# A change to a kernel

A Trainium2 kernel in raw Bass. Each change is traced through the code before it is run; then its result is given, and at the end why.

## The inputs

From the reference program:

~~~python
kernel_name = 'mk_flamingo_gated_d2_seqx_r4_c5b442'
~~~

The reference program's inputs, by name, type and shape:

~~~text
x: float32 [32, 256, 256]
ctx_1024: float32 [32, 77, 256]
g_xattn: float32 [2]
g_ffn: float32 [2]
L0_xattn_wq: float32 [256, 256]
L0_xattn_bq: float32 [256]
L0_xattn_wk: float32 [256, 256]
L0_xattn_bk: float32 [256]
L0_xattn_wv: float32 [256, 256]
L0_xattn_bv: float32 [256]
L0_xattn_wo: float32 [256, 256]
L0_xattn_bo: float32 [256]
L0_ffn_gate_weight: float32 [16, 256]
L0_ffn_We_gate: float32 [16, 256, 128]
L0_ffn_We_up: float32 [16, 256, 128]
L0_ffn_We_down: float32 [16, 128, 256]
L0_ffn_Ws_gate: float32 [256, 256]
L0_ffn_Ws_up: float32 [256, 256]
L0_ffn_Ws_down: float32 [256, 256]
L1_xattn_Wq: float32 [256, 256]
L1_xattn_Wk: float32 [256, 256]
L1_xattn_Wv: float32 [256, 256]
L1_xattn_Wo: float32 [256, 256]
L1_ffn_w1: float32 [1024, 256]
L1_ffn_conv_w: float32 [1024, 1, 3]
L1_ffn_conv_b: float32 [1024]
L1_ffn_w2: float32 [256, 1024]
~~~

## The kernel

This version passes the check below. Parts that the changes do not touch are left out, as marked.

~~~python
from contextlib import ExitStack
import numpy as np
import concourse.bass as bass
from concourse import mybir
F32 = mybir.dt.float32
F16 = mybir.dt.float16
F32R = mybir.dt.float32r
I32 = mybir.dt.int32
U32 = mybir.dt.uint32
ALU = mybir.AluOpType
ACT = mybir.ActivationFunctionType
AX = mybir.AxisListType
P = 128
BATCH, SEQ, D, CTX = 32, 256, 256, 77
# ... lines 15 to 23 left out
TPB = SEQ // P
TILES = BATCH * TPB
E, TOPK, INTER = 16, 2, 128
INTER_S = 256
HID = 1024
HC = HID // P
PAIRS = TILES * P * TOPK
MT_TILES = ((PAIRS - E) // P + E + 1) // 2 * 2
EPS = 1e-5
MAGIC = 12582912.0
OFF16 = 1536.0
# ... lines 35 to 66 left out
def repeat(ap, dims):
    return bass.AP(ap.tensor, ap.offset, [list(ap.ap[0])] + [list(d) for d in dims])
def build(nc, a, out):
    ctx = ExitStack()
    with ctx:
        def sb(name, shape, dt=F32):
            return ctx.enter_context(nc.sbuf_tensor(name, shape, dt))
# ... lines 74 to 79 left out
        def const(name):
            c, n = CONST[name]
            return cst[:, c:c + n]
        ident = const("ident")
        ones = const("ones")
        ident16 = sb("ident16", [P, P], F16)
# ... lines 86 to 89 left out
        tg = sb("tg", [P, 4])
        carrier = sb("carrier", [P, 1])
        carrier2 = sb("carrier2", [P, 1])
        half_neg = sb("half_neg", [P, TPB])
        w_att = sb("w_att", [P, 4, 2, D])
        w_gate = sb("w_gate", [P, 2, E])
        stat_m = sb("stat_m", [P, TILES, 1])
        stat_r = sb("stat_r", [P, TILES, 1])
        top = sb("top", [P, TILES, TOPK])
        pos = sb("pos", [P, TOPK, TILES])
# ... lines 100 to 112 stand in the diff
            name = name if isinstance(name, str) else name[0]
            if name not in s:
                s[name] = sem(name)
            return s[name]
        def wait(eng, name, value):
            if isinstance(value, int) and value <= 0:
                return
            if not isinstance(name, str) and name[1] == 1:
                value = value + PER_LAYER[name[0]]
            eng.wait_ge(S(name), value)
# ... lines 123 to 125 left out
        PER_LAYER.update((n, BATCH) for n in ("var", "rstd", "xn", "xnT_mm", "xnT", "k_mm", "kTh", "kTl", "kBh", "kBl", "v_mm", "vB",
                                              "q_mm", "qh", "ql", "mxT_mm", "mxT", "oT_mm", "oT", "proj", "x_out"))
# ... lines 128 to 134 left out
        def wait_alone(eng, name, value):
            wait(eng, name, value)
            if eng is nc.gpsimd:
                eng.tensor_tensor(carrier2[:], half_neg[:, 0:1], half_neg[:, 0:1], ALU.add)
            else:
                eng.memset(carrier[:], 0.0)
        def slots(eng, n, body, unroll=2, tail=1):
            turns = n // unroll
            for i in range(unroll):
                body(i, i)
            with eng.Fori(1, turns - tail) as j:
                for u in range(unroll):
                    body(unroll * j + u, u)
            for i in range(n - tail * unroll, n):
                body(i, i % unroll)
        def staged(eng, n, unroll, stages):
            def body(j, u):
                for lead, f in stages:
                    if not isinstance(j, int) or 0 <= j + lead < n:
                        f(j + lead, (u + lead) % unroll)
            for j in range(-max(lead for lead, _ in stages), 0):
                body(j, j % unroll)
            slots(eng, n, body, unroll=unroll, tail=2)
        def nth(i, par, per, unroll=2):
            return (i - par + unroll) * (per // unroll)
        def last(i, n):
            return isinstance(i, int) and i == n - 1
        def early(i, n):
            return isinstance(i, int) and i < n
# ... lines 164 to 166 left out
        def _(sp):
            sp.dma_start(cst[:], a["consts"]).then_inc(S("const_in"), 16)
            sp.dma_start(head_rows_in[:], a["head_rows"]).then_inc(S("head_rows_in"), 16)
            sp.dma_start(bias[:], a["bias_T"]).then_inc(S("small_in"), 16)
            sp.dma_start(bo_row[:], bass.AP(a["bo"].tensor, 0, [[0, P], [1, D]])).then_inc(S("small_in"), 16)
# ... lines 172 to 177 stand in the diff
            act.wait_ge(S("small_in"), SMALL)
            act.activation(tg[:], gates[:], ACT.Tanh).then_inc(S("tanh"), 1)
        @part("vector")
        def _(dve):
            dve.wait_ge(S("const_in"), 16)
            dve.tensor_copy(ident16[:], ident).then_inc(S("ident16"), 1)
            dve.wait_ge(S("head_rows_in"), 16)
            dve.tensor_copy(minus_head[:], head_rows_in[:]).then_inc(S("ident16"), 1)
            dve.wait_ge(S("tanh"), 1)
            dve.tensor_scalar(bo_row[:], bo_row[:], tg[:, 0:1], None, ALU.mult).then_inc(S("bo_gated"), 1)
        @part("gpsimd")
        def _(pool):
            pool.memset(half_neg[:], -0.5).then_inc(S("half_neg"), 1)
            pool.memset(zeros[:], 0.0).then_inc(S("zeros"), 1)
# ... lines 192 to 195 left out
        def attention(L):
# ... lines 197 to 246 left out
            def _(sp):
                if L == 1:
                    wait(sp, ("proj", 0), BATCH)
                    for r in range(RING):
                        sp.wait_ge(S(f"y_out{r}"), 16 * MT_TILES // RING)
# ... lines 252 to 254 left out
                if L == 0:
                    sp.wait_ge(S("ident16"), 2)
                def load(i, par):
# ... lines 258 to 262 left out
                    if L == 0:
                        if not early(i, 2):
                            wait(sp, q("bn"), 2 * (i - 1))
                        sp.dma_start(x[:, bass.ds(TPB * i, TPB), :],
                                     a["x"].rearrange("(t p) d -> p t d", p=P)[:, bass.ds(TPB * i, TPB), :]
                                     ).then_inc(S(f"x_in{par}"), 16)
                    if L == 0:
                        if early(i, 1):
                            sp.wait_ge(S("zeros"), 1)
                            for u, n in enumerate(("Ws_gate", "Ws_up")):
                                sp.dma_start(w_sgu[:, :, u], a[n].rearrange("(k p) n -> p k n", p=P)
# ... lines 274 to 282 stand in the diff
                def maxima_T(i, par):
                    wait(pe, q("mx"), 8 * i + 8)
                    wait(pe, q("kTl"), i + 1)
                    if router and not early(i, 2):
                        wait(pe, "el", i - 1)
                    for t in range(TPB):
                        mm = pe.transpose(kb[:, 256 + t * P:256 + (t + 1) * P], mx[:, t, :], ident)
# ... lines 290 to 301 left out
                def project(i, par):
                    wait(pe, q("oT"), i + 1)
                    wait(pe, q("ql"), i + 2 if not last(i, BATCH) else i + 1)
# ... lines 305 to 309 left out
                def scores_T(i, par):
# ... lines 311 to 313 left out
                    for g in range(CH):
                        if g >= 2:
                            wait(pe, q("exp"), 5 * i + g - 1)
                        for u in range(2):
# ... lines 318 to 320 left out
                            high, low = (kb_[par][:, hf, c * P:(c + 1) * P] for kb_ in (kBh, kBl))
# ... lines 322 to 326 left out
                def project_kqv(i, par):
# ... lines 328 to 338 left out
                    if not early(i, 2):
                        wait(pe, q("x_out"), i - 1)
# ... lines 341 to 382 left out
                def router_T(i, par):
                    wait(pe, "xn2", i + 1)
                    wait(pe, q("xnT"), min(i + 3, BATCH) if isinstance(i, int) else i + 3)
# ... lines 386 to 390 left out
                def router_logits(i, par):
                    wait(pe, "x2T", i + 1)
                    wait(pe, q("kTl"), min(i + 3, BATCH) if isinstance(i, int) else i + 3)
# ... lines 394 to 416 left out
                if L == 1:
                    pe.wait_ge(S("ye"), MT_TILES)
# ... lines 419 to 427 left out
                def body(i, par):
                    maxima_T(i, par)
                    if not last(i, BATCH):
                        tokens_T(i + 1, 1 - par)
                    if not early(i, 1):
                        project(i - 1, 1 - par)
                    scores_T(i, par)
                    if not last(i, BATCH):
                        project_kqv(i + 1, 1 - par)
                    interleaved(i, par)
                    if router and not early(i, 1):
                        router_T(i - 1, 1 - par)
                        router_logits(i - 1, 1 - par)
                    output_T(i, par)
# ... lines 442 to 447 left out
            def _(act):
# ... lines 449 to 502 left out
                def router_exp(i):
# ... lines 504 to 506 left out
                    act.activation(el[:].rearrange("p a b -> p (a b)"), kb[:, 256:256 + TPB * E], ACT.Exp,
                                   scale=-1.0).then_inc(S("el"), 1)
                tokens_T(0)
                keys_queries(0, 0)
                def body(i, par):
                    maxima_T(i)
                    if not last(i, BATCH):
                        tokens_T(i + 1)
                    exps(i)
                    if not last(i, BATCH):
                        keys_queries(i + 1, 1 - par)
                    if router and not early(i, 1):
                        router_copy(i - 1)
                        router_exp(i - 1)
                    output_T(i)
# ... lines 522 to 526 left out
            def _(dve):
# ... lines 528 to 533 left out
                def stat(i, par):
# ... lines 535 to 560 left out
                def keys_queries(i, par):
                    wait(dve, q("kTh"), i + 1)
                    for hf in range(HALF):
                        o, h, r = kTl[:, hf, :], kTh[:, hf, :].bitcast(F32), kb[:, hf * CTX:(hf + 1) * CTX]
                        if L == 0:
                            ins = dve.scalar_tensor_tensor(o, r, bias[:, 1, hf:hf + 1], h, ALU.add, ALU.subtract)
                        else:
                            ins = dve.tensor_tensor(o, r, h, ALU.subtract)
                    ins.then_inc(S(q("kTl")), 1)
                    wait(dve, q("qh"), i + 1)
                    for hf in range(HALF):
                        o, h, r = ql[par][:, hf, :], qh[par][:, hf, :].bitcast(F32), pj[:, hf * SEQ:(hf + 1) * SEQ]
                        if L == 0:
                            ins = dve.scalar_tensor_tensor(o, r, bias[:, 0, hf:hf + 1], h, ALU.add, ALU.subtract)
                        else:
                            ins = dve.tensor_tensor(o, r, h, ALU.subtract)
# ... lines 577 to 582 left out
                def largest(i, n):
                    t, g = divmod(n, 4)
                    wait(dve, q("s_mm"), 8 * i + n + 1)
                    if n == 0 and not early(i, 1):
                        wait(dve, q("mxT_mm"), i)
                    dve.tensor_reduce(mx[:, t, 4 * g:4 * g + 4],
                                      sc[n % 2][:, 0:4 * CTX].rearrange("p (h k) -> p h k", h=4),
                                      AX.X, ALU.max).then_inc(S(q("mx")), 1)
# ... lines 591 to 599 left out
                def residual(i):
                    wait(dve, q("proj"), i + 1)
                    if L == 0:
                        wait(dve, "x_bias", i + 1)
                    for t in range(TPB):
                        ins = dve.scalar_tensor_tensor(tile(i, t), pj[:, t * D:(t + 1) * D], tg[:, L:L + 1], tile(i, t),
                                                       ALU.mult, ALU.add)
                    ins.then_inc(S(q("x_out")), 1)
# ... lines 608 to 624 left out
                    dve.tensor_copy(stat_m[:, bass.ds(TPB * i, TPB), :], mv2[:, :, 0:1]).then_inc(S("stat"), 1)
# ... lines 626 to 656 left out
                def body(i, par):
# ... lines 658 to 661 left out
                    ahead = not (isinstance(i, int) and i >= BATCH - 2)
# ... lines 663 to 686 left out
            def _(pool):
# ... lines 688 to 694 left out
                def rsqrt(i):
                    wait(pool, q("var"), i + 1)
                    pool.tensor_tensor(rstd[:], var[:], half_neg[:], ALU.pow).then_inc(S(q("rstd")), 1)
                def spread(i, par):
                    for src, dst, name in ((kTh, kBh, "kBh"), (kTl, kBl, "kBl")):
# ... lines 700 to 702 left out
                        for hf in range(HALF):
                            ins = pool.tensor_tensor(dst[par][:, hf, 0:ROWS].rearrange("p (h k) -> p h k", h=HH),
# ... lines 705 to 707 left out
                def add_bias(i):
                    wait(pool, q("xn"), i + 1)
                    xt = x[:, bass.ds(TPB * i, TPB), :]
# ... lines 711 to 715 left out
                def gather(i, par):
# ... lines 717 to 721 left out
                    for t in range(TPB):
                        for k in range(TOPK):
                            n = TOPK * t + k
                            pool.indirect_dma_start(
                                yg[par][:, n, :], None, slot_y[:],
                                bass.IndirectOffsetOnAxis(ap=idx[par][:, n:n + 1], axis=0)).then_inc(S(f"yg{par}"), 16)
# ... lines 728 to 739 left out
                def body(i, par):
                    if router and not early(i, 1):
                        wait(pool, "var2", i)
                        pool.tensor_tensor(rstd2[:], var2[:], half_neg[:], ALU.pow).then_inc(S("rstd2"), 1)
                    ahead = not (isinstance(i, int) and i >= BATCH - 2)
                    if ahead:
                        rsqrt(i + 2)
                        if L == 0:
                            add_bias(i + 2)
                    if not last(i, BATCH):
                        spread(i + 1, 1 - par)
                    if combine and ahead and not (isinstance(i, int) and i + 3 >= BATCH):
                        gather(i + 3, 1 - par)
# ... lines 753 to 761 left out
        both = rb("both", [P, TILES, E])
# ... lines 763 to 774 left out
        def _(pe):
            pe.wait_ge(S("both"), 1)
            for b in range(2):
                r = both[:].rearrange("p t e -> p (t e)")[:, 512 * b:512 * (b + 1)]
                pe.matmul(banks[b][:], ones, r, start=True, stop=True).then_inc(S("counts"), 1)
                pe.matmul(banks[2 + b][:], const("before"), r, start=True, stop=True).then_inc(S("counts"), 1)
        @part("vector")
        def _(dve):
            step = [0]
            def done(ins):
                step[0] += 1
                ins.then_inc(S("route"), 1)
                dve.wait_ge(S("route"), step[0])
            dve.wait_ge(S("hot"), TOPK * BATCH)
            dve.tensor_tensor(both[:], hot[:, 0], hot[:, 1], ALU.add).then_inc(S("both"), 1)
# ... lines 790 to 817 left out
            for b in range(2):
                o = other[:].rearrange("p t e -> p (t e)")[:, 512 * b:512 * (b + 1)]
                ins = dve.tensor_tensor(o, o, banks[2 + b][:], ALU.add)
# ... lines 821 to 845 left out
        def bk(par, n):
            return banks[4 * par + n]
        @part("gpsimd")
        def _(pool):
            pool.wait_ge(S("routed"), 1)
            pool.wait_ge(S("zero_out"), 16 * BATCH)
            def scatter(i, par):
                if not early(i, 2):
                    wait(pool, f"sent{par}", nth(i, par, 64) - 64)
                pool.tensor_copy(sidx[par][:].rearrange("p (t k) -> p k t", k=TOPK),
                                 slot[:, :, bass.ds(TPB * i, TPB)]).then_inc(S("sidx"), 1)
                wait(pool, "xb", i + 1)
                wait_alone(pool, "sidx", i + 1)
                for t in range(TPB):
                    for k in range(TOPK):
                        n = TOPK * t + k
                        pool.indirect_dma_start(slot_x[:], bass.IndirectOffsetOnAxis(ap=sidx[par][:, n:n + 1], axis=0),
                                                xb[par][:, t, :], None).then_inc(S(f"sent{par}"), 16)
# ... lines 864 to 869 stand in the diff
                    wait(dve, "xsT_mm", i - 1)
                for t in range(TPB):
                    xt = x[:, bass.ds(TPB * i + t, 1), :].rearrange("p a b -> p (a b)")
                    ins = dve.tensor_scalar(xb[par][:, t, :], xt, stat_m[:, bass.ds(TPB * i + t, 1), 0],
                                            stat_r[:, bass.ds(TPB * i + t, 1), 0], ALU.subtract, ALU.mult)
                ins.then_inc(S("xb"), 1)
            def gated(i, par):
# ... lines 877 to 880 left out
                dve.tensor_tensor(hs[par][:].rearrange("p k n -> p (k n)"), sg[par][:].rearrange("p k n -> p (k n)"),
                                  bk(par, 2)[:], ALU.mult).then_inc(S("hs"), 1)
            def residual(i, par):
                wait(dve, "sd_mm", i + 1)
                for t in range(TPB):
                    xt = x[:, bass.ds(TPB * i + t, 1), :].rearrange("p a b -> p (a b)")
                    ins = dve.scalar_tensor_tensor(xt, bk(par, 3)[:, t * D:(t + 1) * D], tg[:, 2:3], xt,
                                                   ALU.mult, ALU.add)
                ins.then_inc(S("xs_out"), 1)
# ... lines 890 to 896 stand in the diff
                residual(i, par)
                if not last(i, BATCH):
                    gated(i + 1, 1 - par)
            slots(dve, BATCH, body)
        @part("scalar")
        def _(act):
            act.wait_ge(S("routed"), 1)
            def half(i, par):
# ... lines 905 to 907 left out
                act.activation(xsT[par][:].rearrange("p k n -> p (k n)"), bk(par, 0)[:], ACT.Copy).then_inc(S("xsT"), 1)
# ... lines 909 to 911 left out
                act.activation(sg[par][:].rearrange("p k n -> p (k n)"), bk(par, 1)[:], ACT.Silu).then_inc(S("sg"), 1)
            slots(act, BATCH, half)
        @part("tensor")
        def _(pe):
# ... lines 916 to 936 left out
            def down(i, par):
# ... lines 938 to 940 left out
                for t in range(TPB):
                    for k in range(2):
                        mm = pe.matmul(bk(par, 3)[:, t * D:(t + 1) * D], hs[par][:, k, t * P:(t + 1) * P],
                                       w_sdn[:, k, :], start=k == 0, stop=k == 1)
# ... lines 945 to 950 stand in the diff
                    gate_up(i + 1, 1 - par)
                down(i, par)
            slots(pe, BATCH, body)
        @part("sync")
        def _(sp):
# ... lines 956 to 963 left out
            def load(j, r):
                if not early(j, RING):
                    wait(sp, "xeT_mm", j - RING + 1)
                sp.dma_start(xe[r][:], slot_x[bass.ds(j * P, P), :]).then_inc(S(f"xe{r}"), 16)
            def store(j, r):
                wait(sp, "ye", j + 1)
                sp.dma_start(slot_y[bass.ds(j * P, P), :], ye[r][:]).then_inc(S(f"y_out{r}"), 16)
            staged(sp, MT_TILES, RING, [(7, load), (0, store)])
        @part("tensor")
        def _(pe):
# ... lines 974 to 992 left out
            def turn_h(j, r):
# ... lines 994 to 996 left out
                pe.transpose(bk(r % 2, 3)[:, 0:P], he[r % 2][:], ident).then_inc(S("heT_mm"), 1)
# ... lines 998 to 1006 left out
        def _(act):
            def copy_x(j, r):
# ... lines 1009 to 1011 left out
                act.activation(xeT[r % 2][:].rearrange("p k n -> p (k n)"), bk(r % 2, 0)[:, 0:2 * P],
                               ACT.Copy).then_inc(S("xeT"), 1)
            def silu(j, r):
                wait(act, "gu_mm", j + 1)
                if not early(j, 2):
                    wait(act, "he", j - 1)
                act.activation(ge[r % 2][:], bk(r % 2, 1)[:, 0:INTER], ACT.Silu).then_inc(S("ge"), 1)
            staged(act, MT_TILES, RING, [(2, silu), (3, copy_x)])
        @part("vector")
        def _(dve):
            def gated(j, r):
# ... lines 1023 to 1025 left out
                dve.tensor_tensor(he[r % 2][:], ge[r % 2][:], bk(r % 2, 1)[:, INTER:2 * INTER],
                                  ALU.mult).then_inc(S("he"), 1)
            def copy_h(j, r):
# ... lines 1029 to 1031 left out
                dve.tensor_copy(heT[r % 2][:], bk(r % 2, 3)[:, 0:P]).then_inc(S("heT"), 1)
            def copy_y(j, r):
# ... lines 1034 to 1036 left out
                dve.tensor_copy(ye[r][:], bk(r % 2, 2)[:, 0:D]).then_inc(S("ye"), 1)
            staged(dve, MT_TILES, RING, [(2, gated), (1, copy_h), (0, copy_y)])
        rt.close()
        moe.close()
        att = ExitStack()
        attention(1)
        att.close()
# ... lines 1044 to 1080 stand in the diff
                             x[:, bass.ds(TPB * i, TPB), :]).then_inc(S("out"), 16)
            slots(sp, BATCH, store)
# ... lines 1083 to 1194 stand in the diff
                wait(act, "bsc", i + 1)
                if not early(i, 1):
                    wait(act, "q2T_mm", 2 * i)
                for t in range(TPB):
                    for b in range(2):
# ... lines 1200 to 1303 stand in the diff
            def run(eng, name=name):
                for f in programs[name]:
                    f(eng)
            engine(run)
def kernel(**inputs):
# ... lines 1309 to 1332 left out
    ins = {n: nc.dram_tensor("in_" + n, v.shape, mybir.dt.from_np(v.dtype), kind="ExternalInput").ap()
# ... lines 1334 to 1338 left out
~~~

## The check

Each version is built for the chip and then run in the instruction-level simulator with its race detector on. The run must end, and the outputs must be finite and agree with the reference within bounds. A version can fail by a data race, a semaphore race, a deadlock, NaN or inf, wrong values, a read of memory that it has not written, or a refusal by the build. The simulator fills memory that was never written with NaN and refuses most reads of bytes that still belong to an earlier tile. The race detector takes semaphore waits and drains, with what follows from them, as order. Queue order serves between TensorE's matmuls and transposes, except in the row-tile case below; on another engine it does not order a compute instruction's write after an earlier compute instruction's read, whatever the distance. It also counts as data races, when nothing orders them, two engines on one PSUM bank and 32-partition quadrant, reads included; two matmuls from different row tiles of one tiling mode into one bank and quadrant; and two Pool instructions in which different Q7 cores both read or both write the same 16 partitions, the cores being counted from each operand's start partition. A wait on an engine's compute instruction covers its earlier compute instructions. Most reads of SBUF or PSUM bytes last written under another tensor's name are refused, padding included.

## Change 1, to the kernel above

~~~diff
--- before.py
+++ after.py
@@ -100,13 +100,19 @@
         slot = sb("slot", [P, TOPK, TILES], I32)
         mix = sb("mix", [P, TOPK, TILES])
         expert_of = sb("expert_of", [1, MT_TILES], I32)
+        w1q = sb("w1q", [P, 2, HID], F32R)
+        w2q = sb("w2q", [P, HC, D], F16)
+        cw, cb = sb("cw", [P, HC, 3]), sb("cb", [P, HC])
+        wback = sb("wback", [P, 2])
         moe = ExitStack()
         def mb(name, shape, dt=F32):
             return moe.enter_context(nc.sbuf_tensor(name, shape, dt))
+        w1r, w2r = mb("w1r", [P, 2, HID]), mb("w2r", [P, HC, D])
+        wsum, wmean, wscale = mb("wsum", [P, 2]), mb("wmean", [P, 2]), mb("wscale", [P, 2])
         w_sgu = mb("w_sgu", [P, 2, 2, INTER_S])
         w_sdn = mb("w_sdn", [P, 2, D])
         hot = mb("hot", [P, TOPK, TILES, E])
-        zeros = mb("zeros", [P, MT_TILES * D // BATCH])
+        zeros = mb("zeros", [P, MT_TILES * D // BATCH // 2])
         banks = [ctx.enter_context(nc.psum_tensor(f"bank{i}", [P, 512], F32)) for i in range(8)]
         s = {}
         def S(name):
@@ -172,6 +178,8 @@
             sp.dma_start(gates[:, 0:2], bass.AP(a["g_xattn"].tensor, 0, [[0, P], [1, 2]])).then_inc(S("small_in"), 16)
             sp.dma_start(gates[:, 2:4], bass.AP(a["g_ffn"].tensor, 0, [[0, P], [1, 2]])).then_inc(S("small_in"), 16)
             sp.dma_start(w_gate[:], a["gate_wT"].rearrange("(k p) e -> p k e", p=P)).then_inc(S("small_in"), 16)
+            sp.dma_start(cw[:], a["conv_w"]).then_inc(S("ffn_in"), 16)
+            sp.dma_start(cb[:], a["conv_b"]).then_inc(S("ffn_in"), 16)
         SMALL = 5 * 16
         @part("scalar")
         def _(act):
@@ -274,9 +282,11 @@
                                              ).then_inc(S("moe_in"), 16)
                             sp.dma_start(w_sdn[:], a["Ws_down"].rearrange("(k p) n -> p k n", p=P)
                                          ).then_inc(S("moe_in"), 16)
+                            sp.dma_start(w1r[:], a["w1T"].rearrange("(k p) n -> p k n", p=P)).then_inc(S("ffn_in"), 16)
+                            sp.dma_start(w2r[:], a["w2T"].rearrange("(c p) n -> p c n", p=P)).then_inc(S("ffn_in"), 16)
                         rows = MT_TILES * D // BATCH
                         sp.dma_start(slot_x.rearrange("(p t) d -> p (t d)", p=P)[:, bass.ds(rows * i, rows)],
-                                     zeros[:]).then_inc(S("zero_out"), 16)
+                                     repeat(zeros[:], [[0, 2], [1, rows // 2]])).then_inc(S("zero_out"), 16)
                 slots(sp, BATCH, load)
             @part("tensor")
             def _(pe):
@@ -864,6 +874,28 @@
             slots(pool, BATCH, scatter)
         @part("vector")
         def _(dve):
+            def ternary_sums():
+                dve.wait_ge(S("ffn_in"), 64)
+                for n, r in enumerate((w1r, w2r)):
+                    dve.tensor_reduce(wsum[:, n:n + 1], r[:].rearrange("p a b -> p (a b)"), AX.X, ALU.add,
+                                      apply_absolute_value=True).then_inc(S("wsum"), 1)
+            def ternary_weights():
+                step = [0]
+                def done(ins):
+                    step[0] += 1
+                    ins.then_inc(S("prep"), 1)
+                    dve.wait_ge(S("prep"), step[0])
+                dve.wait_ge(S("wmean_mm"), 1)
+                dve.tensor_scalar(wmean[:], bk(0, 3)[:, 0:2], 1.0 / (D * HID), 1e-5, ALU.mult, ALU.max).then_inc(S("wmean"), 1)
+                dve.wait_ge(S("wmean"), 1)
+                done(dve.reciprocal(wscale[:], wmean[:]))
+                done(dve.tensor_copy(wback[:], wmean[:]))
+                done(dve.tensor_scalar(wback[:, 1:2], wback[:, 1:2], tg[:, 3:4], None, ALU.mult))
+                for n, (r, w) in enumerate(((w1r, w1q), (w2r, w2q))):
+                    r2, w2 = r[:].rearrange("p a b -> p (a b)"), w[:].rearrange("p a b -> p (a b)")
+                    done(dve.tensor_scalar(r2, r2, wscale[:, n:n + 1], MAGIC, ALU.mult, ALU.add))
+                    done(dve.tensor_scalar(r2, r2, MAGIC, 1.0, ALU.subtract, ALU.min))
+                    done(dve.tensor_scalar(w2, r2, -1.0, None, ALU.max))
             def norm(i, par):
                 if not early(i, 2):
                     wait(dve, f"sent{par}", nth(i, par, 64) - 64)
@@ -890,7 +922,9 @@
             dve.wait_ge(S("stat"), 2 * BATCH)
             norm(0, 0)
             norm(1, 1)
+            ternary_sums()
             gated(0, 0)
+            ternary_weights()
             def body(i, par):
                 if not (isinstance(i, int) and i >= BATCH - 2):
                     norm(i + 2, par)
@@ -945,6 +979,9 @@
                 mm.then_inc(S("sd_mm"), 1)
             turn(0, 0)
             gate_up(0, 0)
+            pe.wait_ge(S("wsum"), 2)
+            pe.matmul(bk(0, 3)[:, 0:2], ones, wsum[:], start=True, stop=True).then_inc(S("wmean_mm"), 1)
+            pe.wait_ge(S("wmean"), 1)
             def body(i, par):
                 if not last(i, BATCH):
                     turn(i + 1, 1 - par)
@@ -1044,37 +1081,27 @@
         fd = ExitStack()
         def fb(name, shape, dt=F32):
             return fd.enter_context(nc.sbuf_tensor(name, shape, dt))
-        w1r, w2r = fb("w1r", [P, 2, HID]), fb("w2r", [P, HC, D])
-        w1q, w2q = fb("w1q", [P, 2, HID], F16), fb("w2q", [P, HC, D], F16)
-        wsum, wmean, wscale = fb("wsum", [P, 2]), fb("wmean", [P, 2]), fb("wscale", [P, 2])
-        wback = fb("wback", [P, 2])
         ones16, moff16 = fb("ones16", [P, P], F16), fb("moff16", [P, P], F16)
-        off1 = fb("off1", [P, HC])
         w2sum = fb("w2sum", [P, D], F16)
-        cw, cb = fb("cw", [P, HC, 3]), fb("cb", [P, HC])
         dst_, dmv = fb("dst_", [P, TPB, 6]), fb("dmv", [P, TPB, 2])
         dvar, drstd = fb("dvar", [P, TPB]), fb("drstd", [P, TPB])
         dxn = [fb(f"dxn{i}", [P, TPB, D]) for i in (0, 1)]
-        am, asc, ainv = fb("am", [P, TPB]), [fb(f"asc{i}", [P, TPB]) for i in (0, 1)], fb("ainv", [P, TPB])
-        diag = [fb(f"diag{i}", [P, TPB, P]) for i in (0, 1)]
+        am = fb("am", [P, TPB])
+        asc, ainv = ([fb(f"{n}{i}", [P, TPB]) for i in (0, 1)] for n in ("asc", "ainv"))
         q1 = fb("q1", [P, TPB, D], F16)
-        q1T = [fb(f"q1T{i}", [P, 2, SEQ], F16) for i in (0, 1)]
-        inv_row = [fb(f"inv_row{i}", [P, SEQ]) for i in (0, 1)]
-        hsc = fb("hsc", [P, HC, SEQ + 2])
+        xq = fb("xq", [P, TPB, D])
+        xqh, xql = ([fb(f"{n}{i}", [P, 2, SEQ], F32R) for i in (0, 1)] for n in ("xqh", "xql"))
+        left = fb("left", [P, HC, SEQ])
         cv = [fb(f"cv{i}", [P, HC, SEQ]) for i in (0, 1)]
         bm, bm1 = fb("bm", [P, TPB, 2]), fb("bm1", [P, TPB])
         bsc, binv = fb("bsc", [P, TPB]), fb("binv", [P, TPB])
         q2 = fb("q2", [P, TPB, HID], F16)
         q2T = fb("q2T", [P, TPB, HC, P], F16)
+        h_bank = ((1, 2, 3, 1), (2, 3, 1, 2))
         def b16(n):
             return banks[n][:].bitcast(F16)
         @part("sync")
         def _(sp):
-            wait(sp, ("x_out", 1), BATCH)
-            sp.dma_start(w1r[:], a["w1T"].rearrange("(k p) n -> p k n", p=P)).then_inc(S("ffn_in"), 16)
-            sp.dma_start(w2r[:], a["w2T"].rearrange("(c p) n -> p c n", p=P)).then_inc(S("ffn_in"), 16)
-            sp.dma_start(cw[:], a["conv_w"]).then_inc(S("ffn_in"), 16)
-            sp.dma_start(cb[:], a["conv_b"]).then_inc(S("ffn_in"), 16)
             def store(i, par):
                 wait(sp, "y2", i + 1)
                 sp.dma_start(out.rearrange("(t p) d -> p t d", p=P)[:, bass.ds(TPB * i, TPB), :],
@@ -1083,112 +1110,116 @@
             sp.wait_ge(S("out"), 16 * BATCH)
         @part("vector")
         def _(dve):
-            step = [0]
-            def done(ins):
-                step[0] += 1
-                ins.then_inc(S("prep"), 1)
-                dve.wait_ge(S("prep"), step[0])
-            dve.tensor_copy(ones16[:], ones)
-            dve.tensor_copy(moff16[:], const("minus_off"))
-            dve.memset(hsc[:, :, 0:1], 0.0)
-            dve.memset(hsc[:, :, SEQ + 1:], 0.0).then_inc(S("ffn_const"), 1)
-            dve.wait_ge(S("ffn_in"), 64)
-            dve.tensor_reduce(wsum[:, 0:1], w1r[:].rearrange("p a b -> p (a b)"), AX.X, ALU.add,
-                              apply_absolute_value=True).then_inc(S("wsum"), 1)
-            dve.tensor_reduce(wsum[:, 1:2], w2r[:].rearrange("p a b -> p (a b)"), AX.X, ALU.add,
-                              apply_absolute_value=True).then_inc(S("wsum"), 1)
-            dve.wait_ge(S("wmean_mm"), 1)
-            done(dve.tensor_scalar(wmean[:], banks[0][:, 0:2], 1.0 / (D * HID), 1e-5, ALU.mult, ALU.max))
-            done(dve.reciprocal(wscale[:], wmean[:]))
-            done(dve.tensor_scalar(wback[:], wmean[:], 1.0 / 127.0, None, ALU.mult))
-            done(dve.tensor_scalar(wback[:, 1:2], wback[:, 1:2], tg[:, 3:4], None, ALU.mult))
-            for n, (r, w) in enumerate(((w1r, w1q), (w2r, w2q))):
-                r2, w2 = r[:].rearrange("p a b -> p (a b)"), w[:].rearrange("p a b -> p (a b)")
-                done(dve.tensor_scalar(r2, r2, wscale[:, n:n + 1], MAGIC, ALU.mult, ALU.add))
-                done(dve.tensor_scalar(r2, r2, MAGIC, 1.0, ALU.subtract, ALU.min))
-                done(dve.tensor_scalar(w2, r2, -1.0, None, ALU.max))
-            dve.memset(carrier[:], 0.0).then_inc(S("ternary"), 1)
-            dve.wait_ge(S("wsums_mm"), 2)
-            dve.tensor_scalar(off1[:], banks[1][:, 0:HC], OFF16, None, ALU.mult).then_inc(S("offs"), 1)
-            dve.tensor_copy(w2sum[:], banks[2][:, 0:D]).then_inc(S("offs"), 1)
-            dve.wait_ge(S("offs"), 2)
-            def front(i, par):
+            def stat(i, par):
                 for t in range(TPB):
                     xt = x[:, bass.ds(TPB * i + t, 1), :].rearrange("p a b -> p (a b)")
                     dve.bn_stats(dst_[:, t, :], xt).then_inc(S("dbn"), 1)
                 wait_alone(dve, "dbn", 2 * i + 2)
                 for t in range(TPB):
                     dve.bn_aggr(dmv[:, t, :], dst_[:, t, :]).then_inc(S("dmv"), 1)
-                wait_alone(dve, "dmv", 2 * i + 2)
+                wait(dve, "dmv", 2 * i + 2)
                 dve.tensor_scalar(dvar[:], dmv[:, :, 1], EPS, None, ALU.add).then_inc(S("dvar"), 1)
+            def front(i, par):
                 wait(dve, "drstd", i + 1)
                 if not early(i, 2):
                     wait(dve, "q1", i - 1)
-                    wait(dve, "ib_mm", i - 1)
                 for t in range(TPB):
                     xt = x[:, bass.ds(TPB * i + t, 1), :].rearrange("p a b -> p (a b)")
                     ins = dve.tensor_scalar(dxn[par][:, t, :], xt, dmv[:, t, 0:1], drstd[:, t:t + 1], ALU.subtract, ALU.mult)
                 ins.then_inc(S("dxn"), 1)
                 wait(dve, "dxn", i + 1)
                 dve.tensor_reduce(am[:], dxn[par][:], AX.X, ALU.max, apply_absolute_value=True).then_inc(S("am"), 1)
-                wait(dve, "am", 3 * i + 1)
-                dve.tensor_scalar(am[:], am[:], 1e-5, None, ALU.max).then_inc(S("am"), 1)
-                wait(dve, "am", 3 * i + 2)
-                dve.tensor_scalar(ainv[:], am[:], wback[:, 0:1], None, ALU.mult).then_inc(S("ainv"), 1)
-                dve.reciprocal(am[:], am[:]).then_inc(S("am"), 1)
-                wait(dve, "am", 3 * i + 3)
-                dve.tensor_scalar(asc[par][:], am[:], 127.0, None, ALU.mult).then_inc(S("asc"), 1)
+                wait(dve, "am", 2 * i + 1)
+                dve.tensor_scalar(am[:], am[:], 1e-5, 1.0 / 127.0, ALU.max, ALU.mult).then_inc(S("am"), 1)
+                wait(dve, "am", 2 * i + 2)
+                dve.reciprocal(asc[par][:], am[:]).then_inc(S("asc"), 1)
+                dve.tensor_scalar(ainv[par][:], am[:], wback[:, 0:1], None, ALU.mult).then_inc(S("ainv"), 1)
+            def scaled(i, par):
                 wait(dve, "ainv", i + 1)
-                for t in range(TPB):
-                    ins = dve.tensor_scalar(diag[par][:, t, :], ident, ainv[:, t:t + 1], None, ALU.mult)
-                ins.then_inc(S("diag"), 1)
-            def rescale(i, par):
-                wait(dve, "inv_row", i + 1)
+                wait(dve, "q1", i + 1)
                 if not early(i, 1):
-                    wait(dve, "mid", 8 * i)
-                for c in range(HC):
-                    if c % 2 == 0:
-                        wait(dve, "h_mm", 4 * i + c // 2 + 1)
-                    ins = dve.scalar_tensor_tensor(hsc[:, c, 1:SEQ + 1], banks[2 + c // 2 % 2][:, c % 2 * SEQ:(c % 2 + 1) * SEQ],
-                                                   off1[:, c:c + 1], inv_row[par][:], ALU.subtract, ALU.mult)
-                    ins.then_inc(S("hsc"), 1)
-            def taps(i, par):
-                for c in range(HC):
+                    wait(dve, "xqT_mm", i)
+                for t in range(TPB):
+                    ins = dve.tensor_scalar(xq[:, t, :], q1[:, t, :], OFF16, ainv[par][:, t:t + 1], ALU.subtract, ALU.mult)
+                ins.then_inc(S("xq"), 1)
+            def low(i, par):
+                wait(dve, "xqh", i + 1)
+                dve.tensor_tensor(xql[par][:].rearrange("p k n -> p (k n)"), banks[0][:],
+                                  xqh[par][:].rearrange("p k n -> p (k n)").bitcast(F32), ALU.subtract).then_inc(S("xql"), 1)
+            def taps(i, par, b):
+                for c in (2 * b, 2 * b + 1):
                     wait(dve, "mid", 8 * i + c + 1)
-                    dve.scalar_tensor_tensor(cv[par][:, c, :], hsc[:, c, 0:SEQ], cw[:, c, 0:1], cv[par][:, c, :],
+                    hb = banks[h_bank[par][b]][:, c % 2 * SEQ:(c % 2 + 1) * SEQ]
+                    dve.scalar_tensor_tensor(cv[par][:, c, 0:SEQ - 1], hb[:, 1:SEQ], cw[:, c, 2:3], cv[par][:, c, 0:SEQ - 1],
                                              ALU.mult, ALU.add).then_inc(S("tap"), 1)
-                for c in range(HC):
-                    wait(dve, "tap", 16 * i + c + 1)
-                    dve.scalar_tensor_tensor(cv[par][:, c, :], hsc[:, c, 2:SEQ + 2], cw[:, c, 2:3], cv[par][:, c, :],
-                                             ALU.mult, ALU.add).then_inc(S("tap"), 1)
-            def largest(i, par):
-                for t in range(TPB):
-                    for b in range(2):
-                        wait(dve, "gT_mm", 4 * i + 2 * t + b + 1)
-                        dve.tensor_reduce(bm[:, t, b:b + 1], banks[4 + 2 * t + b][:], AX.X, ALU.max,
-                                          apply_absolute_value=True).then_inc(S("bm"), 1)
-                wait(dve, "bm", 8 * i + 4)
-                dve.tensor_tensor(bm1[:], bm[:, :, 0], bm[:, :, 1], ALU.max).then_inc(S("bm"), 1)
-                wait(dve, "bm", 8 * i + 5)
-                dve.tensor_scalar(bm1[:], bm1[:], 1e-5, None, ALU.max).then_inc(S("bm"), 1)
-                wait(dve, "bm", 8 * i + 6)
-                dve.tensor_scalar(binv[:], bm1[:], wback[:, 1:2], None, ALU.mult).then_inc(S("bm"), 1)
-                dve.reciprocal(bm1[:], bm1[:]).then_inc(S("bm"), 1)
-                wait(dve, "bm", 8 * i + 8)
-                dve.tensor_scalar(bsc[:], bm1[:], 127.0, None, ALU.mult).then_inc(S("bsc"), 1)
-            def copy_q2(i, par):
-                for t in range(TPB):
-                    wait(dve, "q2T_mm", 2 * i + t + 1)
-                    if t == 0 and not early(i, 1):
-                        wait(dve, "y2_mm", 2 * i)
-                    dve.tensor_copy(q2T[:, t].rearrange("p c n -> p (c n)"), b16(4 + 2 * t)).then_inc(S("q2T"), 1)
-            def residual(i, par):
-                for t in range(TPB):
-                    wait(dve, "y2_mm", 2 * i + t + 1)
-                    xt = x[:, bass.ds(TPB * i + t, 1), :].rearrange("p a b -> p (a b)")
-                    ins = dve.scalar_tensor_tensor(xt, banks[5 + 2 * t][:, 0:D], binv[:, t:t + 1], xt, ALU.mult, ALU.add)
-                ins.then_inc(S("y2"), 1)
-            staged(dve, BATCH, 2, [(0, largest), (1, rescale), (0, copy_q2), (1, taps), (0, residual), (2, front)])
+            def largest(i, b):
+                for t in range(TPB):
+                    wait(dve, "gT_mm", 4 * i + 2 * b + t + 1)
+                    dve.tensor_reduce(bm[:, t, b:b + 1], banks[4 + 2 * t + b][:], AX.X, ALU.max,
+                                      apply_absolute_value=True).then_inc(S("bm"), 1)
+            def scales(i, par):
+                wait(dve, "bm", 4 * i + 4)
+                dve.scalar_tensor_tensor(bm1[:], bm[:, :, 0], 1e-5, bm[:, :, 1], ALU.max, ALU.max).then_inc(S("bmax"), 1)
+                wait(dve, "bmax", i + 1)
+                dve.tensor_scalar(bm1[:], bm1[:], 1.0 / 127.0, None, ALU.mult).then_inc(S("bm127"), 1)
+                wait(dve, "bm127", i + 1)
+                dve.reciprocal(bsc[:], bm1[:]).then_inc(S("bsc"), 1)
+                dve.tensor_scalar(binv[:], bm1[:], wback[:, 1:2], None, ALU.mult).then_inc(S("binv"), 1)
+            def copy_q2(i, t):
+                wait(dve, "q2T_mm", 2 * i + t + 1)
+                if t == 0 and not early(i, 1):
+                    wait(dve, "y2_mm", 2 * i)
+                dve.tensor_copy(q2T[:, t].rearrange("p c n -> p (c n)"), b16(4 + 2 * t)).then_inc(S("q2T"), 1)
+            def residual(i, t):
+                wait(dve, "y2_mm", 2 * i + t + 1)
+                wait(dve, "binv", i + 1)
+                xt = x[:, bass.ds(TPB * i + t, 1), :].rearrange("p a b -> p (a b)")
+                ins = dve.scalar_tensor_tensor(xt, banks[5 + 2 * t][:, 0:D], binv[:, t:t + 1], xt, ALU.mult, ALU.add)
+                if t == 1:
+                    ins.then_inc(S("y2"), 1)
+            dve.tensor_copy(ones16[:], ones)
+            dve.tensor_copy(moff16[:], const("minus_off"))
+            dve.memset(left[:, :, 0:1], 0.0).then_inc(S("ffn_const"), 1)
+            stat(0, 0)
+            front(0, 0)
+            scaled(0, 0)
+            dve.wait_ge(S("w2sum_mm"), 1)
+            dve.tensor_copy(w2sum[:], banks[4][:, 0:D]).then_inc(S("w2sum"), 1)
+            low(0, 0)
+            stat(1, 1)
+            front(1, 1)
+            scaled(1, 1)
+            for b in range(4):
+                taps(0, 0, b)
+            low(1, 1)
+            stat(2, 0)
+            taps(1, 1, 0)
+            def body(i, par):
+                mid, ahead = not last(i, BATCH), not (isinstance(i, int) and i >= BATCH - 2)
+                if ahead:
+                    front(i + 2, par)
+                if mid:
+                    taps(i + 1, 1 - par, 1)
+                for b in range(2):
+                    largest(i, b)
+                scales(i, par)
+                if ahead:
+                    scaled(i + 2, par)
+                if mid:
+                    taps(i + 1, 1 - par, 2)
+                if not (isinstance(i, int) and i >= BATCH - 3):
+                    stat(i + 3, 1 - par)
+                if ahead:
+                    low(i + 2, par)
+                copy_q2(i, 0)
+                if mid:
+                    taps(i + 1, 1 - par, 3)
+                copy_q2(i, 1)
+                for t in range(TPB):
+                    residual(i, t)
+                if ahead:
+                    taps(i + 2, par, 0)
+            slots(dve, BATCH, body, tail=2)
         @part("scalar")
         def _(act):
             def quant2(i, par):
@@ -1200,104 +1231,158 @@
                         ins = act.activation(q2[:, t, 512 * b:512 * (b + 1)], banks[4 + 2 * t + b][:], ACT.Copy,
                                              scale=bsc[:, t:t + 1], bias=OFF16)
                     ins.then_inc(S("q2"), 1)
-            def middle(i, par):
-                if not early(i, 2):
+            def taps(i, par, b):
+                wait(act, "h_mm", 4 * i + b + 1)
+                if b == 0 and not early(i, 2):
                     wait(act, "gT_mm", 4 * (i - 1))
-                for c in range(HC):
-                    wait(act, "hsc", 8 * i + c + 1)
-                    act.activation(cv[par][:, c, :], hsc[:, c, 1:SEQ + 1], ACT.Identity, scale=cw[:, c, 1:2],
+                for c in (2 * b, 2 * b + 1):
+                    hb = banks[h_bank[par][b]][:, c % 2 * SEQ:(c % 2 + 1) * SEQ]
+                    act.activation(left[:, c, 1:SEQ], hb[:, 0:SEQ - 1], ACT.Copy, scale=cw[:, c, 0:1])
+                    act.activation(cv[par][:, c, :], hb, ACT.Identity, scale=cw[:, c, 1:2],
                                    bias=cb[:, c:c + 1]).then_inc(S("mid"), 1)
-            def silu(i, par):
-                for h in range(2):
-                    wait(act, "tap", 16 * i + 12 + 4 * h)
-                    o = cv[par][:, 4 * h:4 * h + 4, :].rearrange("p c n -> p (c n)")
-                    act.activation(o, o, ACT.Silu).then_inc(S("silu"), 1)
+            def silu(i, par, h):
+                wait(act, "conv", 4 * i + 2 * h + 2)
+                o = cv[par][:, 4 * h:4 * h + 4, :].rearrange("p c n -> p (c n)")
+                act.activation(o, o, ACT.Silu).then_inc(S("silu"), 1)
             def quant1(i, par):
                 wait(act, "asc", i + 1)
-                wait(act, "dxn", i + 1)
                 if not early(i, 1):
-                    wait(act, "q1T_mm", i)
+                    wait(act, "xq", i)
                 for t in range(TPB):
                     ins = act.activation(q1[:, t, :], dxn[par][:, t, :], ACT.Copy, scale=asc[par][:, t:t + 1], bias=OFF16)
                 ins.then_inc(S("q1"), 1)
-            def copies(i, par):
-                wait(act, "q1T_mm", i + 1)
+            def high(i, par):
+                wait(act, "xqT_mm", i + 1)
                 if not early(i, 2):
                     wait(act, "h_mm", 4 * (i - 1))
-                act.activation(q1T[par][:].rearrange("p k n -> p (k n)"), b16(0)[:, 0:2 * SEQ], ACT.Copy).then_inc(S("q1T"), 1)
-                wait(act, "ib_mm", i + 1)
-                if not early(i, 2):
-                    wait(act, "hsc", 8 * (i - 1))
-                act.activation(inv_row[par][:], banks[1][:, 0:SEQ], ACT.Copy).then_inc(S("inv_row"), 1)
-            act.wait_ge(S("offs"), 2)
-            staged(act, BATCH, 2, [(0, quant2), (1, middle), (1, silu), (2, quant1), (2, copies)])
+                act.activation(xqh[par][:].rearrange("p k n -> p (k n)"), banks[0][:], ACT.Copy).then_inc(S("xqh"), 1)
+            act.wait_ge(S("ffn_const"), 1)
+            quant1(0, 0)
+            high(0, 0)
+            quant1(1, 1)
+            for b in range(4):
+                taps(0, 0, b)
+            high(1, 1)
+            silu(0, 0, 0)
+            taps(1, 1, 0)
+            silu(0, 0, 1)
+            def body(i, par):
+                mid, ahead = not last(i, BATCH), not (isinstance(i, int) and i >= BATCH - 2)
+                if mid:
+                    taps(i + 1, 1 - par, 1)
+                if ahead:
+                    quant1(i + 2, par)
+                if mid:
+                    taps(i + 1, 1 - par, 2)
+                quant2(i, par)
+                if ahead:
+                    high(i + 2, par)
+                if mid:
+                    taps(i + 1, 1 - par, 3)
+                    silu(i + 1, 1 - par, 0)
+                if ahead:
+                    taps(i + 2, par, 0)
+                if mid:
+                    silu(i + 1, 1 - par, 1)
+            slots(act, BATCH, body)
         @part("gpsimd")
         def _(pool):
             def rsqrt(i, par):
                 wait(pool, "dvar", i + 1)
                 pool.tensor_tensor(drstd[:], dvar[:], half_neg[:], ALU.pow).then_inc(S("drstd"), 1)
-            slots(pool, BATCH, rsqrt)
+            def taps(i, par, b):
+                wait(pool, "tap", 8 * i + 2 * b + 2)
+                c = cv[par][:, 2 * b:2 * b + 2, :]
+                pool.tensor_tensor(c, c, left[:, 2 * b:2 * b + 2, :], ALU.add).then_inc(S("conv"), 1)
+            rsqrt(0, 0)
+            rsqrt(1, 1)
+            for b in range(4):
+                taps(0, 0, b)
+            rsqrt(2, 0)
+            taps(1, 1, 0)
+            def body(i, par):
+                if not last(i, BATCH):
+                    taps(i + 1, 1 - par, 1)
+                    taps(i + 1, 1 - par, 2)
+                if not (isinstance(i, int) and i >= BATCH - 3):
+                    rsqrt(i + 3, 1 - par)
+                if not last(i, BATCH):
+                    taps(i + 1, 1 - par, 3)
+                if not (isinstance(i, int) and i >= BATCH - 2):
+                    taps(i + 2, par, 0)
+            slots(pool, BATCH, body, tail=2)
         @part("tensor")
         def _(pe):
-            pe.wait_ge(S("wsum"), 2)
-            pe.matmul(banks[0][:, 0:2], ones, wsum[:], start=True, stop=True).then_inc(S("wmean_mm"), 1)
-            pe.wait_ge(S("ternary"), 1)
             pe.wait_ge(S("ffn_const"), 1)
             for c in range(HC):
-                for k in range(2):
-                    mm = pe.matmul(banks[1][:, c:c + 1], w1q[:, k, c * P:(c + 1) * P], ones16[:, 0:1],
-                                   start=k == 0, stop=k == 1)
-            mm.then_inc(S("wsums_mm"), 1)
-            for c in range(HC):
-                mm = pe.matmul(banks[2][:, 0:D], ones16[:], w2q[:, c, :], start=c == 0, stop=c == HC - 1)
-            mm.then_inc(S("wsums_mm"), 1)
-            pe.wait_ge(S("offs"), 2)
+                mm = pe.matmul(banks[4][:, 0:D], ones16[:], w2q[:, c, :], start=c == 0, stop=c == HC - 1)
+            mm.then_inc(S("w2sum_mm"), 1)
             def front(i, par):
-                wait(pe, "q1", i + 1)
+                wait(pe, "xq", i + 1)
                 if not early(i, 1):
-                    wait(pe, "q1T", i)
-                    wait(pe, "inv_row", i)
+                    wait(pe, "xql", i)
                 for t in range(TPB):
                     for k in range(2):
-                        mm = pe.transpose(b16(0)[:, k * SEQ + t * P:k * SEQ + (t + 1) * P],
-                                          q1[:, t, k * P:(k + 1) * P], ident16[:])
-                mm.then_inc(S("q1T_mm"), 1)
-                wait(pe, "diag", i + 1)
-                pe.matmul(banks[1][:, 0:SEQ], ones, diag[par][:].rearrange("p t n -> p (t n)"),
-                          start=True, stop=True).then_inc(S("ib_mm"), 1)
-            def hidden(i, par):
-                wait(pe, "q1T", i + 1)
-                for b in range(4):
-                    if b >= 2 or not early(i, 1):
-                        wait(pe, "hsc", 8 * i + 2 * b - 2)
-                    for c in (2 * b, 2 * b + 1):
+                        mm = pe.transpose(banks[0][:, k * SEQ + t * P:k * SEQ + (t + 1) * P],
+                                          xq[:, t, k * P:(k + 1) * P], ident)
+                mm.then_inc(S("xqT_mm"), 1)
+            def hidden(i, par, b):
+                if b == 0:
+                    wait(pe, "xql", i + 1)
+                if b == 3 or not early(i, 1):
+                    wait(pe, "tap", 8 * i + (((-2, 0, 0, 2), (-4, -2, 0, 2))[par][b]))
+                for c in (2 * b, 2 * b + 1):
+                    for n, part_ in enumerate((xqh, xql)):
                         for k in range(2):
-                            mm = pe.matmul(banks[2 + b % 2][:, c % 2 * SEQ:(c % 2 + 1) * SEQ], w1q[:, k, c * P:(c + 1) * P],
-                                           q1T[par][:, k, :], start=k == 0, stop=k == 1)
-                    mm.then_inc(S("h_mm"), 1)
+                            mm = pe.matmul(banks[h_bank[par][b]][:, c % 2 * SEQ:(c % 2 + 1) * SEQ], w1q[:, k, c * P:(c + 1) * P],
+                                           part_[par][:, k, :], start=n == 0 and k == 0, stop=n == 1 and k == 1)
+                mm.then_inc(S("h_mm"), 1)
             def turn_g(i, par):
-                if not early(i, 1):
+                if early(i, 1):
+                    pe.wait_ge(S("w2sum"), 1)
+                else:
                     wait(pe, "y2", i)
-                for t in range(TPB):
-                    for b in range(2):
-                        wait(pe, "silu", 2 * i + b + 1)
+                for b in range(2):
+                    wait(pe, "silu", 2 * i + b + 1)
+                    for t in range(TPB):
                         for c in range(4):
                             mm = pe.transpose(banks[4 + 2 * t + b][:, c * P:(c + 1) * P],
                                               cv[par][:, 4 * b + c, t * P:(t + 1) * P], ident)
                         mm.then_inc(S("gT_mm"), 1)
-            def second(i, par):
+            def turn_q2(i, par):
                 for t in range(TPB):
                     wait(pe, "q2", 2 * i + t + 1)
                     for c in range(HC):
                         mm = pe.transpose(b16(4 + 2 * t)[:, c * P:(c + 1) * P], q2[:, t, c * P:(c + 1) * P], ident16[:])
                     mm.then_inc(S("q2T_mm"), 1)
+            def second(i, par):
                 for t in range(TPB):
                     wait(pe, "q2T", 2 * i + t + 1)
                     o = banks[5 + 2 * t][:, 0:D]
                     for c in range(HC):
                         pe.matmul(o, q2T[:, t, c, :], w2q[:, c, :], start=c == 0, stop=False)
                     pe.matmul(o, moff16[:], w2sum[:], start=False, stop=True).then_inc(S("y2_mm"), 1)
-            staged(pe, BATCH, 2, [(0, turn_g), (1, hidden), (0, second), (2, front)])
+            front(0, 0)
+            for b in range(3):
+                hidden(0, 0, b)
+            front(1, 1)
+            hidden(0, 0, 3)
+            hidden(1, 1, 0)
+            def body(i, par):
+                mid, ahead = not last(i, BATCH), not (isinstance(i, int) and i >= BATCH - 2)
+                if mid:
+                    for b in (1, 2):
+                        hidden(i + 1, 1 - par, b)
+                turn_g(i, par)
+                if ahead:
+                    front(i + 2, par)
+                if mid:
+                    hidden(i + 1, 1 - par, 3)
+                turn_q2(i, par)
+                if ahead:
+                    hidden(i + 2, par, 0)
+                second(i, par)
+            slots(pe, BATCH, body)
         fd.close()
         for name, engine in (("sync", block.sync), ("scalar", block.scalar), ("vector", block.vector),
                              ("gpsimd", block.gpsimd), ("tensor", block.tensor)):
~~~

### Trace

1. Hunks in order.
 - Allocation: `w1q` (F32R), `w2q`, `cw`, `cb`, `wback` become persistent; `w1r`, `w2r`, `wsum`, `wmean`, `wscale` enter the moe stack; `zeros` is halved.
 - Setup and attention DMAs: `cw`, `cb`, `w1r`, `w2r` load on `ffn_in`; the zero fill uses `repeat`.
 - MoE vector: `ternary_sums`, `ternary_weights`; semaphores `wsum`, `wmean`, `prep`; PSUM bank 3.
 - MoE tensor: one `wmean_mm` matmul into `bk(0, 3)`.
 - FFN buffers: `hsc`, `diag`, `inv_row` go; `xq`, `xqh`, `xql`, `left`, `h_bank` arrive.
 - FFN vector: new `stat`, `front`, `scaled`, `low`, `taps`, `largest`, `scales`, explicit body.
 - FFN scalar: `taps` reads PSUM and writes `left` and `cv`; semaphores `mid`, `silu`, `xqh`.
 - FFN gpsimd: `taps` adds `left` to `cv`, semaphore `conv`.
 - FFN tensor: `hidden` over banks 1 to 3, `turn_g` on 4 to 7, `front` on bank 0.

2. Zero fill. PAIRS is 64*128*2 = 16384, so MT_TILES = (127 + 17)//2*2 = 144. `rows` = 144*256/32 = 1152; `zeros` holds 576. The source is `[[0, 2], [1, 576]]`, 1152 elements, equal to the destination. A DMA source may repeat. It closes.

3. Is `ffn_in` complete before the sums? Four DMAs add 16 each, and `dve.wait_ge(S("ffn_in"), 64)` takes only the full total. The wait also covers the `cw` and `cb` loads. `w1r` and `w2r` are written by their own DMAs under those names before the reduce. It closes.

4. Do tensor and vector block in the MoE preparation? PE runs `turn(0, 0)`, `gate_up(0, 0)`, then waits `wsum` 2. DVE runs `ternary_sums()` before `gated(0, 0)`, so `wsum` reaches 2 without PE. The matmul then raises `wmean_mm`, DVE reads bank 3 and raises `wmean`, and PE waits for that before its body writes bank 3 through `down`. No cycle, and no overlap on that bank. Each `done` waits on its own increment, so the in-place steps on `r2` are ordered. F32R `w1q` is written by a vector op before its matmul; PE later waits `ffn_const`, raised by DVE after the last `prep` wait.

5. Space. Persistent growth is 8192 + 4096 bytes plus small items, and moe gains about 16384 bytes less 2304. The other allocations are left out, so the total cannot be formed.

6. FFN start, order by hand. PE: `front(0, 0)` needs `xq` 1; DVE gives it after `stat`, `front`, `scaled` with ACT's `quant1(0, 0)`. ACT `high(0, 0)` gives `xqh` 1, DVE `low(0, 0)` gives `xql` 1, after `w2sum_mm`, which PE issued first. `hidden(0, 0, 0..2)` fills banks 1, 2, 3. `front(1, 1)` needs `xq` 2: DVE reaches `scaled(1, 1)` before its taps, and ACT reaches `quant1(1, 1)` before its taps. `hidden(0, 0, 3)` needs `tap` 2. The prologue advances.

7. Does `hidden` overwrite a bank still being read? For par 1, i=1: b=0 uses bank 2, last used by (0, b=1), taps up to 4, and waits 8-4 = 4. b=1 uses bank 3, waits 6. b=2 uses bank 1, waits 8. b=3 reuses bank 2 from its own b=0, waits 10. For par 0, i=2: b=0 on bank 1 needs 14 and waits 14; b=1 on bank 2 needs 16, waits 16; b=2 on bank 3 needs 12, waits 16; b=3 waits 18. Each tap follows `mid`, so ACT's reads are covered too. Last i=31 follows the par 1 row. Closes.

8. `left`: does ACT overwrite it before Pool has read it? `taps(1, 1, 0)` on ACT writes c 0 and 1 after `silu(0, 0, 0)` waited `conv` 2, and Pool's b=0 add is `conv` 1. The later blocks follow `silu(0, 0, 1)` with `conv` 4. In the body, `silu(i + 1, ..., 0)` precedes `taps(i + 2, par, 0)`, and `silu(..., 1)` precedes the rest. Column 0 comes from the memset behind `ffn_const`, and Pool waits on later DVE taps. Closes.

9. Who reads the hidden banks, and at once? ACT per block b:
 `for c in (2 * b, 2 * b + 1):` `hb = banks[h_bank[par][b]][:, c % 2 * SEQ:(c % 2 + 1) * SEQ]`, two activations reading `hb`, the second with `.then_inc(S("mid"), 1)`.
 DVE: `wait(dve, "mid", 8 * i + c + 1)`, then `scalar_tensor_tensor` with `hb[:, 1:SEQ]` of the same bank.
 Take i=0, b=0, bank 1. ACT finishes c=0 and raises `mid` to 1. DVE waits for 1 at c=0 and starts reading bank 1, columns 1 to 255. ACT's next instructions are the two activations for c=1, reading bank 1, columns 256 to 511. They wait for nothing of DVE's: `h_mm` was waited once at the block's start.

10. Is there another order between those two? DVE's c=0 tap would have to wait `mid` 2, or ACT's c=1 would have to wait `tap` 1. Neither line exists; `tap` is waited only by PE and Pool. PE's `h_mm` for the block is raised before either engine reads the bank, so it does not order the two readers against each other. The pair repeats for every block: at i=1, b=2, bank 1, DVE waits `mid` 13 at c=4 while ACT goes on to c=5 in the same bank. Both operands span all 128 partitions, so every quadrant is shared. The Trainium skill's PSUM page states that ScalarE read with VectorE read on one bank and quadrant collides even at disjoint columns. The check counts reads too.

11. The remaining places, briefly. `am`, `bm1`, `dmv` and `asc` reuse follows waits on `ainv`, `binv`, `dxn` and `q1`. `largest` reads banks 4 and 6 for b=0 after `gT_mm`, while PE may write 5 and 7: different banks.

12. Forecast. The DVE c=2b tap against the ACT c=2b+1 activations on one bank has no semaphore path in any schedule, and it arises in the first FFN block. No earlier build or deadlock fault was found; unformed space is the residual doubt. A data race, as a PSUM bank conflict, is expected.

Verdict before the run: it fails with a data race (chance of passing: 6 in 100).

### Result

The version failed with a data race.

~~~text
PsumBankConflict: PSUM bank conflict (core 0): DVE READ(bank1) and the earlier Activation READ(bank1) both use PSUM bank 1, partitions 0-31, and nothing orders them: the earlier instruction is Activation instruction #1162 and engine DVE is only synchronized with Activation instructions through #1160.
Prior Instruction I-1045 : ACT Activation out=[dt.float32@cv0_set+256:[[2048, 128], [1, 256]]] in=[dt.float32@bank1_set+256:[[512, 128], [1, 256]], dt.float32@cb_set+1:[[8, 128], [1, 1]], dt.float32@cw_set+4:[[24, 128], [1, 1]], 0] func=ActivationFunctionType.Identity  update:S[mid]++1
Current Instruction I-3064 : DVE TensorScalarPtr wait:S[mid]>=1 out=[dt.float32@cv0_set:[[2048, 128], [1, 255]]] in=[dt.float32@bank1_set+1:[[512, 128], [1, 255]], dt.float32@cw_set+2:[[24, 128], [1, 1]], dt.float32@cv0_set:[[2048, 128], [1, 255]]] op0=AluOpType.mult reverse0=False op1=AluOpType.add reverse1=False apply_transpose=False is_tensor_scalar_addr=False is_scalar_tensor_tensor=True is_tensor_tensor_scan=False negate_second_output=False  update:S[tap]++1
~~~

## Trying a fix

Steps 9 and 10 already found it: DVE instruction I-3064 waits `mid` 1 and reads `bank1` for c=0, while Activation instruction #1162, I-1045, reads the same bank at offset 256 for c=1. The DVE tap needs the block's second `mid` increment.

~~~diff
--- before.py
+++ after.py
@@ -1149,5 +1149,5 @@
             def taps(i, par, b):
                 for c in (2 * b, 2 * b + 1):
-                    wait(dve, "mid", 8 * i + c + 1)
+                    wait(dve, "mid", 8 * i + 2 * b + 2)
                     hb = banks[h_bank[par][b]][:, c % 2 * SEQ:(c % 2 + 1) * SEQ]
                     dve.scalar_tensor_tensor(cv[par][:, c, 0:SEQ - 1], hb[:, 1:SEQ], cw[:, c, 2:3], cv[par][:, c, 0:SEQ - 1],
~~~

Both DVE taps of a block now follow all four ACT reads of its bank. The next ACT block uses another bank, and reuse waits through `h_mm` and `tap`. ACT needs nothing from the same DVE block to raise `mid`, so no cycle arises. No storage or count changes. Space held, since the run reached this block. A later fault in the rewritten stage or wrong values remain the doubt. Chance of passing: 84 in 100.

The patched version passed the check.

The run confirms that the later `mid` count orders the block's readers and that no further fault of the checked kinds shows; the patched version was not run on a chip. The patch cures the fault. It gives up only the overlap of DVE's first tap in a block with ACT's second half, and keeps the direct PSUM reads. The wait stays inside the loop, so its second execution adds nothing. The printed lines show no other place to mend.

## Why change 1 failed

The rule comes from the message, the check and the Trainium skill's PSUM page: two engines on one bank and quadrant collide when nothing orders them, reads included, and by the page disjoint columns too. That page measured error 1004 and mostly wrong data for such reads on trn2, so on a chip the kernel would go wrong wherever the two overlap in time. Before the change, `rescale` on DVE read the hidden banks, and ACT's `middle` read `hsc` in SBUF.

The trace in hindsight. The forecast was right. Steps 9 and 10 decided it, and the printed waits confirm that `tap` "is waited only by PE and Pool". The recounts agree: 144 tiles, `rows` 1152, tap waits 4, 6, 8, 10 at i=1 and 14, 16, 16, 18 at i=2, and `mid` 13 at i=1, c=4. Step 5 could form no space total because lines are left out. The program reached the simulator, and the patched version, with the same allocations, passed, so space and the deadlock question of steps 4 and 6 are settled for this check.

To carry over. When a change makes two engines access one PSUM bank and 32-partition quadrant, reads and disjoint columns included, check that every pair of their accesses there is ordered one way or the other, not only those to the half being read.
